# A change to a kernel

A Trainium2 kernel in Tile for eight cores. Each change is traced through the code before it is run; then its result is given, and at the end why.

## The inputs

From the reference program:

~~~python
kernel_name = 'mk_prb_d1_jaxref_r4_321df6'
_drawn_inputs = setup_float32
def setup_float32(seed: int=0):
    np.random.seed(seed)
    _w = jnp.asarray
    def _L0_attn_setup():
        import jax, jax.numpy as jnp
        import numpy as np
        NUM_HEADS = 16
        ROPE_BASE = 10000.0
        def _rotate_half(x):
            half = x.shape[-1] // 2
            x1, x2 = (x[..., :half], x[..., half:])
            return jnp.concatenate((-x2, x1), axis=-1)
        def _rope_cos_sin(seq_len, dim, dtype):
            inv_freq = 1.0 / ROPE_BASE ** (jnp.arange(0, dim, 2, dtype=jnp.float32) / dim)
            t = jnp.arange(seq_len, dtype=jnp.float32)
            freqs = jnp.einsum('i,j->ij', t, inv_freq)
            emb = jnp.concatenate((freqs, freqs), axis=-1)
            return (emb.astype(dtype), None)
        key = jax.random.key(0)
        k1, k2, k3 = jax.random.split(key, 3)
        B, S, D = (4, 256, 512)
        return {'hidden_states': jax.random.normal(k1, (B, S, D), dtype=jnp.float32), 'w_qkv': jax.random.normal(k2, (3 * D, D), dtype=jnp.float32) * 0.02, 'b_qkv': jax.random.normal(k3, (3 * D,), dtype=jnp.float32) * 0.02}
    _L0_attn_in = _L0_attn_setup()
    def _L0_ffn_setup():
        import jax, jax.numpy as jnp
        import numpy as np
        GROUP_SIZE = 64
        def ternary_quant(w_fp32, g=GROUP_SIZE):
            w = w_fp32.astype(jnp.bfloat16)
            w_g = w.reshape(-1, g)
            scale = jnp.clip(jnp.mean(jnp.abs(w_g), axis=-1, keepdims=True), 1e-08, None)
            q = jnp.clip(jnp.round(w_g / scale), -1, 1)
            w_hat = (q * scale).reshape(w.shape)
            return w + jax.lax.stop_gradient(w_hat - w)
        def rms_norm(x):
            eps = jnp.finfo(x.dtype).eps.astype(jnp.float32)
            xf = x.astype(jnp.float32)
            inv = jax.lax.rsqrt(jnp.mean(xf * xf, axis=-1, keepdims=True) + eps)
            return (xf * inv).astype(x.dtype)
        key = jax.random.key(0)
        k1, k2, k3 = jax.random.split(key, 3)
        B, S, D = (2, 512, 512)
        H = 4 * D
        x = jax.random.normal(k1, (B, S, D), dtype=jnp.float32).astype(jnp.bfloat16)
        w_gate_up = jax.random.normal(k2, (2 * H, D), dtype=jnp.float32) * 0.02
        w_proj = jax.random.normal(k3, (D, H), dtype=jnp.float32) * 0.02
        return {'x': x, 'w_gate_up': w_gate_up, 'w_proj': w_proj}
    _L0_ffn_in = _L0_ffn_setup()
    _d = {'L0_attn_hidden_states': _L0_attn_in['hidden_states'], 'L0_attn_w_qkv': _L0_attn_in['w_qkv'], 'L0_attn_b_qkv': _L0_attn_in['b_qkv'], 'L0_ffn_w_gate_up': _L0_ffn_in['w_gate_up'], 'L0_ffn_w_proj': _L0_ffn_in['w_proj']}
    _x0 = _d['L0_attn_hidden_states']
    _d['L0_attn_hidden_states'] = jax.random.normal(jax.random.fold_in(jax.random.key(0), 1), (1, 4096, 512), dtype=_x0.dtype)
    del _x0
    return _d
def setup_float32(seed=0):
    import zlib
    import numpy as np
    out = dict(_drawn_inputs(seed))
    spreads = {}
    factors = {'L0_attn_w_qkv': 2.983, 'L0_attn_b_qkv': 3.284}
    for name, (base, spread) in spreads.items():
        noise = np.random.default_rng([zlib.crc32(name.encode()), seed]).standard_normal(out[name].shape)
        drawn = base * np.exp(spread * noise) if base else spread * noise
        out[name] = jnp.asarray(drawn.astype(out[name].dtype))
    for name, factor in factors.items():
        out[name] = (out[name] * factor).astype(out[name].dtype)
    return out
def setup_inputs():
    return {k: jnp.asarray(v).astype(jnp.bfloat16) for k, v in setup_float32(0).items()}
~~~

## The kernel

This version passes the check below.

~~~python
import math
import numpy as np
import concourse.bass as bass
from concourse import mybir
F32 = mybir.dt.float32
BF = mybir.dt.bfloat16
I32 = mybir.dt.int32
ALU = mybir.AluOpType
ACT = mybir.ActivationFunctionType
AX = mybir.AxisListType
ENG = mybir.EngineType
GROUPS = [list(range(8))]
EIGHT = ("core_a", "core_b", "hbm")
S, D, HD = 4096, 512, 32
SCALE = 1.0 / math.sqrt(HD)
TOP = 86.0
PAIR_LIMIT = (TOP / SCALE) ** 2 * 0.97
VS = 2.0 ** -20
L_LOW, L_HIGH, L_FLOOR = VS * math.exp(-50.0), VS * math.exp(TOP - 0.5), 1e-32
MAGIC = 12582912.0
LN_EPS = 1e-5
RMS_EPS = float(np.finfo(np.float32).eps)
def input_shard_spec():
    return {
        "L0_attn_w_qkv": (EIGHT, None),
        "L0_attn_b_qkv": (EIGHT,),
        "L0_ffn_w_gate_up": (EIGHT, None),
        "L0_ffn_w_proj": (None, EIGHT),
    }
def rope_tables():
    inv = 1.0 / 10000.0 ** (np.arange(0, HD, 2, dtype=np.float32) / HD)
    ang = np.arange(S, dtype=np.float32)[None, :] * inv.astype(np.float32)[:, None]
    cos, sin = np.cos(ang), np.sin(ang)
    c = np.concatenate([cos, cos], 0)
    s = np.concatenate([-sin, sin], 0)
    return np.tile(c, (4, 1)).astype(np.float32), np.tile(s, (4, 1)).astype(np.float32)
def kernel(tc, ins, outs):
    import ml_dtypes
    nc = tc.nc
    x = ins["L0_attn_hidden_states"]
    wqkv, bqkv = ins["L0_attn_w_qkv"], ins["L0_attn_b_qkv"]
    wgu_in, wp_in = ins["L0_ffn_w_gate_up"], ins["L0_ffn_w_proj"]
    out = outs[0]
    cosn, sinn = rope_tables()
    cos_d = nc.inline_tensor(cosn.astype(ml_dtypes.bfloat16), name="rope_cos")
    sin_d = nc.inline_tensor(sinn.astype(ml_dtypes.bfloat16), name="rope_sin")
    id_d = nc.inline_tensor(np.eye(128).astype(ml_dtypes.bfloat16), name="ident")
    bones_d = nc.inline_tensor(np.kron(np.eye(4), np.ones((32, 1))).astype(ml_dtypes.bfloat16), name="bones")
    PSUM = bass.MemoryType.PSUM
    with (
        tc.tile_pool(name="const", bufs=1) as cp,
        tc.tile_pool(name="work", bufs=2) as wk,
        tc.tile_pool(name="pp", bufs=6) as ppool,
        tc.tile_pool(name="psS", bufs=3, space=PSUM) as psS,
        tc.tile_pool(name="psV", bufs=1, space=PSUM) as psV,
        tc.tile_pool(name="psF", bufs=1, space=PSUM) as psF,
        tc.tile_pool(name="scratch", bufs=1, space=bass.MemoryType.DRAM) as dp,
    ):
        xT = [cp.tile([128, 8, 4, 128], BF, name=f"xT{i}") for i in range(4)]
        orecv = [xT[s // 2][:, 4 * (s % 2):4 * (s % 2) + 4].rearrange("p r k t -> p (r k t)").rearrange("p (r f) -> p r f", r=8)
                 for s in range(8)]
        wgu = cp.tile([128, 4, 8, 4, 128], BF, name="wgu")
        wp = cp.tile([128, 8, 2, 512], BF, name="wp")
        frecv = [cp.tile([128, 8, 64], BF, name=f"frecv{i}") for i in range(4)]
        fsend = [cp.tile([128, 8, 64], BF, name=f"fsend{i}") for i in range(4)]
        QK = cp.tile([128, S], BF, name="QK")
        KQ = cp.tile([128, S], BF, name="KQ")
        V = cp.tile([128, 32, 2, 33], BF, name="V")
        hT = cp.tile([128, 16, 512], BF, name="hT")
        xn, gu_raw, gu_q, guT = (hT[:, 4 * a:4 * a + 4, :] for a in range(4))
        mine = cp.tile([128, 4, 4, 128], BF, name="mine")
        xt = cp.tile([128, 4, 512], BF, name="xt")
        attn = cp.tile([128, 8, 256], BF, name="attn")
        qk_d = dp.tile([128, S], BF, name="qk_d")
        wp_raw = cp.tile([128, 4, 256], BF, name="wp_raw")
        wp_q = cp.tile([128, 4, 256], BF, name="wp_q")
        wpT = cp.tile([128, 2, 512], BF, name="wpT")
        ident = cp.tile([128, 128], BF, name="ident")
        bones = cp.tile([128, 4], BF, name="bones")
        wq_raw = cp.tile([128, 512], BF, name="wq_raw")
        wv_raw = cp.tile([64, 512], BF, name="wv_raw")
        wA = cp.tile([128, 4, 128], BF, name="wA")
        wV = cp.tile([128, 4, 64], BF, name="wV")
        bqk = cp.tile([128, 1], BF, name="bqk")
        bcol = cp.tile([128, 1], F32, name="bcol")
        bv = cp.tile([1, 64], BF, name="bv")
        bvrow = cp.tile([1, 512], BF, name="bvrow")
        mhalf = cp.tile([128, 4], F32, name="mhalf")
        cmask = cp.tile([128, 2, 128], F32, name="cmask")
        onesrow = cp.tile([1, 128], BF, name="onesrow")
        ones32 = cp.tile([128, 128], F32, name="ones32")
        ssacc = cp.tile([128, 512], F32, name="ssacc")
        rr = cp.tile([128, 4], F32, name="rr")
        rstd = cp.tile([128, 4], F32, name="rstd")
        kp = cp.tile([128, 2], F32, name="kp")
        run = cp.tile([128, 1], F32, name="run")
        lall = cp.tile([128, 64], F32, name="lall")
        gfin = cp.tile([128, 1], F32, name="gfin")
        cnt = cp.tile([128, 1], I32, name="cnt")
        order = tc.manual_schedule(engines={ENG.PE, ENG.Activation, ENG.SP})
        order.__enter__()
        early = tc.manual_schedule(engines={ENG.DVE, ENG.Pool})
        early.__enter__()
        pid = nc.sync.partition_id()
        nc.gpsimd.memset(mhalf[:], -0.5)
        x4 = x[0].rearrange("(i t) c -> t i c", i=4)
        nc.sync.dma_start(out=xt[:, 0, :], in_=x4[bass.ds(pid * 128, 128), 0, :])
        nc.sync.dma_start(out=xt[:, 1:4, :], in_=x4[bass.ds(pid * 128, 128), 1:4, :])
        nc.scalar.dma_start(out=ident[:], in_=id_d[:, :])
        wsrc = wqkv[:, :].rearrange("(h t d) c -> t h d c", h=2, t=3)
        for t in range(2):
            nc.scalar.dma_start(out=wq_raw[64 * t:64 * t + 64, :], in_=wsrc[t])
        nc.scalar.dma_start(out=wv_raw[:], in_=wsrc[2])
        cs = [None] * 4
        def load_cs(i):
            cs[i] = wk.tile([128, 2, 1024], BF, name="cs")
            nc.sync.dma_start(out=cs[i][:, 0, :], in_=cos_d[:, 1024 * i:1024 * i + 1024])
            nc.sync.dma_start(out=cs[i][:, 1, :], in_=sin_d[:, 1024 * i:1024 * i + 1024])
        with nc.allow_non_contiguous_dma(reason="bias columns"):
            bsrc = bqkv[:].rearrange("(h t d) -> t h d", h=2, t=3)
            for t in range(2):
                nc.gpsimd.dma_start(out=bqk[64 * t:64 * t + 64, :], in_=bsrc[t].unsqueeze(2))
            nc.gpsimd.dma_start(out=bv[:].rearrange("p (h d) -> p h d", h=2), in_=bsrc[2].unsqueeze(0))
        load_cs(0)
        warm = cp.tile([1, 1], F32, name="warm")
        nc.vector.memset(warm[:], 0.0)
        nc.scalar.activation(warm[:], warm[:], ACT.Exp)
        nc.vector.memset(onesrow[:], 1.0)
        nc.vector.memset(ones32[:], 1.0)
        nc.vector.memset(kp[:], 0.0)
        nc.vector.memset(run[:], 0.0)
        nc.vector.memset(gfin[:], 1.0)
        coll = tc.collective(
            replica_groups=GROUPS, sems=21,
            shared_outs=[*(t[:] for t in xT), wgu[:], wp[:], *(t[:] for t in frecv)])
        with coll as cc:
            def gather(sem, dst, src, dst_tile):
                inc = cc.remote_dma_broadcast_einops(dst, src, remote_sem=cc.sems[sem], repeat="R p f -> S p R f")
                cc.wait_inc(cc.sems[sem], inc, acquire=[dst_tile])
            tq = psS.tile([128, 4, 128], BF, name="tq", tag="S")
            for kd in range(4):
                nc.tensor.transpose(tq[:, kd, :], wq_raw[:, 128 * kd:128 * kd + 128], ident[:])
            tv = psS.tile([128, 4, 64], BF, name="tv", tag="S")
            for kd in range(4):
                nc.tensor.transpose(tv[:, kd, :], wv_raw[:, 128 * kd:128 * kd + 128], ident[0:64, 0:64])
            nc.scalar.copy(wA[:], tq[:])
            nc.scalar.activation(wV[:], tv[:], ACT.Copy, scale=VS)
            mvs = []
            def ln_stats(i):
                st = wk.tile([128, 6], F32, name="st")
                mv = wk.tile([128, 2], F32, name="mv", bufs=4)
                nc.vector.bn_stats(st[:], xt[:, i, :])
                nc.vector.bn_aggr(mv[:], st[:])
                nc.vector.tensor_scalar(mv[:, 1:2], mv[:, 1:2], LN_EPS, None, op0=ALU.add)
                nc.gpsimd.tensor_tensor(rstd[:, i:i + 1], mv[:, 1:2], mhalf[:, 0:1], op=ALU.pow)
                mvs.append(mv)
            def ln_apply(i):
                nc.vector.tensor_scalar(xn[:, i, :], xt[:, i, :], mvs[i][:, 0:1], rstd[:, i:i + 1],
                                        op0=ALU.subtract, op1=ALU.mult)
                tp = psS.tile([128, 4, 128], BF, name="tp", tag="S")
                for kd in range(4):
                    nc.tensor.transpose(tp[:, kd, :], xn[:, i, 128 * kd:128 * kd + 128], ident[:])
                nc.scalar.copy(mine[:, i, :, :], tp[:])
            def send_x(i):
                gather(i, xT[i][:].rearrange("p r k t -> p r (k t)"), mine[:, i, :, :].rearrange("p k t -> p (k t)"), xT[i][:])
            quant = {}
            def quant_a(key, raw, qt, n):
                g = n // 64
                src = raw.rearrange("p (g e) -> p g e", e=64)
                sc = cp.tile([128, g], F32, name=f"sc{key}")
                scb = cp.tile([128, g], BF, name=f"scb{key}")
                inv = cp.tile([128, g], F32, name=f"inv{key}")
                nc.vector.tensor_reduce(sc[:], src, axis=AX.X, op=ALU.add, apply_absolute_value=True)
                nc.vector.tensor_scalar(scb[:], sc[:], 1.0 / 64, 1e-8, op0=ALU.mult, op1=ALU.max)
                nc.vector.reciprocal(inv[:], scb[:])
                q = qt.rearrange("p (g e) -> p g e", e=64)
                nc.gpsimd.tensor_tensor(q, src, inv[:].unsqueeze(2).to_broadcast([128, g, 64]), op=ALU.mult)
                quant[key] = (qt, q, scb, g)
            def quant_b(key):
                qt, q, scb, g = quant[key]
                nc.vector.tensor_scalar(qt, qt, MAGIC, MAGIC, op0=ALU.add, op1=ALU.subtract)
                nc.vector.tensor_scalar(qt, qt, 1.0, -1.0, op0=ALU.min, op1=ALU.max)
                nc.gpsimd.tensor_tensor(q, q, scb[:].unsqueeze(2).to_broadcast([128, g, 64]), op=ALU.mult)
            def gu_send(m):
                tw = psF.tile([128, 4, 128], BF, name="tw", tag="F")
                for kd in range(4):
                    nc.tensor.transpose(tw[:, kd, :], gu_q[:, m, 128 * kd:128 * kd + 128], ident[:])
                dst = guT[:, m, :].rearrange("p (k t) -> p k t", k=4)
                nc.vector.tensor_copy(dst, tw[:])
                gather(4 + m, wgu[:, m].rearrange("p r k t -> p r (k t)"), guT[:, m, :], wgu[:, m])
            def wp_send():
                for hb in range(2):
                    tw = psF.tile([128, 4, 128], BF, name="tw", tag="F")
                    for m in range(4):
                        nc.tensor.transpose(tw[:, m, :], wp_q[:, m, 128 * hb:128 * hb + 128], ident[:])
                    nc.vector.tensor_copy(wpT[:, hb, :], tw[:].rearrange("p m t -> p (m t)"))
                gather(8, wp[:].rearrange("p r k t -> p r (k t)"), wpT[:].rearrange("p k t -> p (k t)"), wp[:])
            raws, qbs, sqs, mxs, shs, t1s, qks = {}, {}, {}, {}, {}, {}, {}
            def qk_mm(j, pool, tag, on_act=False):
                i, r0 = j // 2, 4 * (j % 2)
                if j % 2 == 0:
                    qbs[i] = wk.tile([128, 1024], BF, name="qb")
                    sqs[i] = wk.tile([128, 1024], BF, name="sq")
                    shs[i] = wk.tile([128, 1024], BF, name="sh", bufs=1)
                    t1s[i] = wk.tile([128, 1024], BF, name="t1", bufs=1)
                    raws[i] = wk.tile([128, 1024], BF, name="raw")
                c = slice(512 * (j % 2), 512 * (j % 2) + 512)
                ps = pool.tile([128, 512], F32, name="ps", tag=tag)
                for kd in range(4):
                    nc.tensor.matmul(ps[:], wA[:, kd, :], xT[i][:, r0:r0 + 4, kd, :], start=kd == 0, stop=kd == 3)
                if on_act:
                    nc.scalar.activation(qbs[i][:, c], ps[:], ACT.Identity, bias=bcol[:, 0:1])
                    nc.scalar.activation(sqs[i][:, c], ps[:], ACT.Square, bias=bcol[:, 0:1])
                else:
                    nc.vector.tensor_scalar(qbs[i][:, c], ps[:], bcol[:, 0:1], None, op0=ALU.add)
            def square(i, c0, c1):
                nc.gpsimd.tensor_tensor(sqs[i][:, c0:c1], qbs[i][:, c0:c1], qbs[i][:, c0:c1], op=ALU.mult)
            def rope_cos(i, c0, c1, eng):
                eng.tensor_tensor(t1s[i][:, c0:c1], qbs[i][:, c0:c1], cs[i][:, 0, c0:c1], op=ALU.mult)
            def rope_sh(i, c0, c1):
                nc.vector.stream_shuffle(shs[i][:, c0:c1], qbs[i][:, c0:c1], [(a + 16) % 32 for a in range(32)])
            def rope_sin(i, c0, c1):
                nc.vector.tensor_tensor(shs[i][:, c0:c1], shs[i][:, c0:c1], cs[i][:, 1, c0:c1], op=ALU.mult)
            def rope_add(i, c0, c1):
                dst = QK[:, c0:c1] if (i, c0) == (0, 0) else raws[i][:, c0:c1]
                nc.vector.tensor_tensor(dst, t1s[i][:, c0:c1], shs[i][:, c0:c1], op=ALU.add)
                if c1 == 1024:
                    if i + 2 < 4:
                        load_cs(i + 2)
                    if i == 0:
                        nc.sync.dma_start(out=qk_d[:, 0:512], in_=QK[:, 0:512])
                        nc.sync.dma_start(out=qk_d[:, 512:1024], in_=raws[0][:, 512:1024])
                        nc.sync.dma_start(out=wp_raw[:], in_=wp_in[:, :].rearrange("(m p) c -> p m c", p=128))
                    else:
                        nc.sync.dma_start(out=qk_d[:, 1024 * i:1024 * i + 1024], in_=raws[i][:])
            def swap(sl, eng):
                if eng is nc.scalar:
                    nc.scalar.copy(KQ[0:64, sl], QK[64:128, sl])
                    nc.scalar.copy(KQ[64:128, sl], QK[0:64, sl])
                else:
                    eng.tensor_copy(KQ[0:64, sl], QK[64:128, sl])
                    eng.tensor_copy(KQ[64:128, sl], QK[0:64, sl])
            def v_chunk(i, pool, tag, on_act=False):
                ps = pool.tile([128, 8, 64], F32, name="ps", tag=tag)
                nc.tensor.matmul(ps[:].rearrange("p r f -> p (r f)"), onesrow[:], bvrow[:], start=True, stop=False, skip_group_check=True)
                for r in range(8):
                    for kd in range(4):
                        nc.tensor.matmul(ps[:, r, :], xT[i][:, r, kd, :], wV[:, kd, :], start=False, stop=kd == 3, skip_group_check=True)
                dst, src = V[:, 8 * i:8 * i + 8, :, 0:32], ps[:].rearrange("p r (h d) -> p r h d", h=2)
                if on_act:
                    nc.scalar.copy(dst, src)
                else:
                    nc.vector.tensor_copy(dst, src)
            gates = {}
            def norm1(j):
                i = j // 2
                ps = psF.tile([4, 512], F32, name="ps", tag="F")
                nc.tensor.matmul(ps[:], bones[:], sqs[i][:, 512 * (j % 2):512 * (j % 2) + 512], start=True, stop=True)
                if j % 2 == 0:
                    mxs[i] = wk.tile([4, 8], BF, name="mx")
                b0 = 4 * (j % 2)
                nc.vector.tensor_reduce(mxs[i][:, b0:b0 + 4], ps[:].rearrange("p (b t) -> p b t", b=4), axis=AX.X, op=ALU.max)
            def norm2(i):
                n = 8
                ps = psF.tile([128, 4, n], F32, name="ps", tag="F")
                row = wk.tile([128, 4, n], F32, name="row")
                pre = wk.tile([128, 2, n + 1], F32, name="pre")
                pr = wk.tile([128, 2, n], F32, name="pr")
                rm = wk.tile([128, 1], F32, name="rm")
                gt = cp.tile([128, 1], F32, name=f"gt{i}")
                gates[i] = gt
                for a in range(4):
                    nc.tensor.matmul(ps[:, a, :], ident[0:4, a:a + 1].to_broadcast([4, 128]), mxs[i][:], start=True, stop=True)
                nc.vector.tensor_copy(row[:], ps[:])
                nc.vector.tensor_copy(pre[:, :, 0], kp[:])
                for h in range(2):
                    k = row[:, 2 + h, :]
                    nc.vector.tensor_tensor_scan(pre[:, h, 1:n + 1], k, k, kp[:, h:h + 1], op0=ALU.max, op1=ALU.max)
                nc.vector.tensor_tensor(pr[:], row[:, 0:2, :], pre[:, :, 0:n], op=ALU.mult)
                nc.vector.tensor_copy(kp[:], pre[:, :, n])
                nc.vector.tensor_reduce(rm[:], pr[:].rearrange("p h b -> p (h b)"), axis=AX.X, op=ALU.max)
                nc.vector.tensor_tensor(run[:], run[:], rm[:], op=ALU.max)
                nc.vector.tensor_scalar(gt[:], run[:], PAIR_LIMIT, None, op0=ALU.is_le)
            def gate_qk(i, c0, c1, eng):
                sl = slice(1024 * i + c0, 1024 * i + c1)
                raw = raws[i][:, c0:c1]
                nc.vector.tensor_scalar(QK[:, sl], raw, gates[i][:], None, op0=ALU.mult)
                eng.tensor_copy(KQ[0:64, sl], QK[64:128, sl])
                eng.tensor_copy(KQ[64:128, sl], QK[0:64, sl])
            gates_m1 = {}
            def ffn_gate(k):
                m, r = k // 4, k % 4
                ps = psF.tile([128, 512], F32, name="ps", tag="F")
                for kd in range(4):
                    nc.tensor.matmul(ps[:], wgu[:, m, r, kd, :], mine[:, :, kd, :], start=kd == 0, stop=kd == 3)
                gc = wk.tile([128, 512], F32, name="gc")
                nc.vector.tensor_copy(gc[:], ps[:])
                gates_m1[k] = gc
            def ffn_act(k):
                gc = gates_m1[k]
                th = wk.tile([128, 512], F32, name="th")
                nc.scalar.activation(th[:], gc[:], ACT.Tanh, scale=0.5)
                m1 = th
                nc.vector.scalar_tensor_tensor(m1[:], th[:], 1.0, gc[:], op0=ALU.add, op1=ALU.mult)
                gates_m1[k] = m1
            def ffn_up(k):
                m, r = k // 4, k % 4
                hi = 4 * r + m
                ps = psF.tile([128, 512], F32, name="ps", tag="F")
                for kd in range(4):
                    nc.tensor.matmul(ps[:], wgu[:, m, 4 + r, kd, :], mine[:, :, kd, :], start=kd == 0, stop=kd == 3)
                nc.vector.scalar_tensor_tensor(hT[:, hi, :], gates_m1[k][:], 0.5, ps[:], op0=ALU.mult, op1=ALU.mult)
                if k == 0:
                    nc.gpsimd.tensor_tensor(ssacc[:], hT[:, hi, :], hT[:, hi, :], op=ALU.mult)
                else:
                    hsq = wk.tile([128, 512], F32, name="hsq")
                    nc.gpsimd.tensor_tensor(hsq[:], hT[:, hi, :], hT[:, hi, :], op=ALU.mult)
                    nc.gpsimd.tensor_tensor(ssacc[:], ssacc[:], hsq[:], op=ALU.add)
            def ffn_ss():
                ps = psS.tile([128, 4], F32, name="ss", tag="S")
                for tt in range(4):
                    nc.tensor.matmul(ps[:, tt:tt + 1], ssacc[:, 128 * tt:128 * tt + 128], ones32[:, 0:1], start=True, stop=True)
                ssm = wk.tile([128, 4], F32, name="ssm")
                nc.vector.tensor_scalar(ssm[:], ps[:], 1.0 / 2048, RMS_EPS, op0=ALU.mult, op1=ALU.add)
                nc.gpsimd.tensor_tensor(rr[:], ssm[:], mhalf[:], op=ALU.pow)
            proj_ps = {}
            def ffn_proj(tt, part):
                if part == 0:
                    proj_ps[tt] = psF.tile([128, 512], F32, name="ps", tag="F")
                ps = proj_ps[tt]
                for m in range(4 * part, 4 * part + 4):
                    nc.tensor.matmul(ps[:], hT[:, m, 128 * tt:128 * tt + 128], wp[:, m // 2, m % 2, :], start=m == 0, stop=m == 15)
                if part == 3:
                    nc.vector.scalar_tensor_tensor(fsend[tt][:], ps[:].rearrange("p (s f) -> p s f", s=8), rr[:, tt:tt + 1],
                                                   xt[:, tt, :].rearrange("p (s f) -> p s f", s=8), op0=ALU.mult, op1=ALU.add)
                    inc = cc.remote_dma_broadcast_einops(frecv[tt][:], fsend[tt][:], remote_sem=cc.sems[9 + tt], rearrange="R p S f -> S p R f")
                    cc.wait_inc(cc.sems[9 + tt], inc, acquire=[frecv[tt][:]])
            units = []
            for s in range(8):
                units += [(s, "A", 4 * s), (s, "B", 4 * s + 1), (s, "C", 4 * s + 2)]
                units += [(s, "full", kb) for kb in range(4 * s)]
            n_units = len(units)
            last = {u[0]: n for n, u in enumerate(units)}
            probs = {}
            def segs(u):
                s, kind, kb = u
                if kind in ("full", "A"):
                    return [(kb, 0, 0)]
                if kind == "B":
                    return [(kb, 1, 0), (kb + 2, 3, 384)]
                return [(kb, 2, 0)]
            def scores(ns, after_first=None):
                tiles = {}
                for n in ns:
                    u = units[n]
                    s = u[0]
                    g = 64 * (n % 2)
                    kt, qt = (KQ, QK) if g == 0 else (QK, KQ)
                    ps = psS.tile([128, 2, 512], F32, name="sc", tag="S")
                    tiles[n] = ps
                    for h in range(2):
                        p0 = g + 32 * h
                        for kb, qb, col in segs(u):
                            w = 128 * (4 - qb)
                            nc.tensor.matmul(ps[:, h, col:col + w], kt[p0:p0 + 32, 128 * kb:128 * kb + 128],
                                             qt[p0:p0 + 32, 512 * s + 128 * qb:512 * s + 512],
                                             start=True, stop=True, tile_position=(p0, 0))
                for n in ns:
                    u = units[n]
                    ps = tiles[n]
                    if u[1] != "full":
                        with tc.high_priority(offset=80):
                            for kb, qb, col in segs(u):
                                blk = ps[:, :, col:col + 128]
                                nc.vector.scalar_tensor_tensor(blk, blk, TOP / SCALE, cmask[:], op0=ALU.min, op1=ALU.add)
                                w = 128 * (4 - qb)
                                if s == 0 and w > 128:
                                    rest = ps[:, :, col + 128:col + w]
                                    nc.vector.tensor_scalar(rest, rest, TOP / SCALE, None, op0=ALU.min)
                    P = ppool.tile([128, 2, 512], BF, name="P")
                    w = 256 if u[1] == "C" else 512
                    nc.scalar.activation(P[:, :, 0:w], ps[:, :, 0:w], ACT.Exp, scale=SCALE)
                    probs[n] = P
                    if after_first is not None:
                        after_first()
                        after_first = None
            acc = {}
            def pv(n):
                u = units[n]
                s = u[0]
                P = probs.pop(n)
                first = s not in acc
                if first:
                    acc[s] = psV.tile([128, 4, 2, 33], F32, name="acc")
                a = acc[s]
                done = n == last[s]
                for kb, qb0, col in segs(u):
                    for h in range(2):
                        for qb in range(qb0, 4):
                            c = col + 128 * (qb - qb0)
                            nc.tensor.matmul(a[:, qb, h, :], P[:, h, c:c + 128], V[:, kb, h, :],
                                             start=first, stop=(done and h == 1 and qb == 3), skip_group_check=True)
                            first = False
                if s == 7 and u[1] == "C":
                    nc.vector.tensor_copy(lall[:, 56:64].rearrange("p (q h) -> p q h", q=4), a[:, :, :, 32])
                if done:
                    av = wk.tile([128, 4, 2, 33], F32, name="av")
                    with tc.high_priority(offset=120):
                        nc.vector.tensor_copy(av[:], a[:])
                    l = av[:, :, :, 32]
                    if s < 7:
                        nc.vector.tensor_copy(lall[:, 8 * s:8 * s + 8].rearrange("p (q h) -> p q h", q=4), l)
                    rl = wk.tile([128, 4, 2, 1], F32, name="rl")
                    nc.vector.tensor_scalar(rl[:, :, :, 0], l, L_FLOOR, None, op0=ALU.max)
                    nc.vector.reciprocal(rl[:], rl[:])
                    if s == 7:
                        nc.vector.tensor_scalar(rl[:], rl[:], gfin[:], None, op0=ALU.mult)
                    nc.vector.tensor_tensor(attn[:, s, :].rearrange("p (q h d) -> p q h d", q=4, h=2), av[:, :, :, 0:32],
                                            rl[:].to_broadcast([128, 4, 2, 32]), op=ALU.mult)
            def flag():
                lm = wk.tile([128, 2], F32, name="lm")
                nc.vector.tensor_reduce(lm[:, 0:1], lall[:], axis=AX.X, op=ALU.min)
                nc.vector.tensor_reduce(lm[:, 1:2], lall[:], axis=AX.X, op=ALU.max)
                nc.vector.tensor_scalar(lm[:, 0:1], lm[:, 0:1], L_LOW, None, op0=ALU.is_lt)
                nc.vector.tensor_scalar(lm[:, 1:2], lm[:, 1:2], L_HIGH, None, op0=ALU.is_gt)
                nv = wk.tile([1, 1], F32, name="nv")
                nc.vector.tensor_scalar(nv[:], run[0:1, :], PAIR_LIMIT, None, op0=ALU.is_gt)
                ps = psF.tile([128, 1], F32, name="ps", tag="F")
                nc.tensor.matmul(ps[:], ones32[:], lm[:, 0:1], start=True, stop=False)
                nc.tensor.matmul(ps[:], ones32[:], lm[:, 1:2], start=False, stop=False)
                nc.tensor.matmul(ps[:], ones32[0:1, :], nv[:], start=False, stop=True)
                nc.vector.tensor_copy(cnt[:], ps[:])
                nc.vector.tensor_scalar(gfin[:], ps[:], 0.5, None, op0=ALU.is_lt)
            def safe_path():
                qa = hT[0:32].rearrange("p (h a) b -> p h (a b)", h=2)
                ka = wp[0:32].rearrange("p (h a) k b -> p h (a k b)", h=2)
                flat = wgu[:].rearrange("p m r k t -> p (m r k t)")
                sc = flat[:, 0:8192].bitcast(F32)
                P = flat[:, 8192:12288]
                PT = flat[:, 12288:16384].rearrange("p (k t) -> p k t", k=32)
                for h in range(2):
                    nc.sync.dma_start(out=qa[:, h, :], in_=qk_d[32 * h:32 * h + 32, :])
                    nc.sync.dma_start(out=ka[:, h, :], in_=qk_d[64 + 32 * h:96 + 32 * h, :])
                kidx = mine[:].rearrange("p i k t -> p (i k t)").bitcast(F32)
                mk = xt[:].rearrange("p i c -> p (i c)").bitcast(F32)
                qidx = wk.tile([128, 4], F32, name="qidx", bufs=1)
                nc.gpsimd.iota(kidx, pattern=[[1, 1024]], base=0, channel_multiplier=0, allow_small_or_imprecise_dtypes=True)
                nc.gpsimd.iota(qidx[:], pattern=[[-1024, 4]], base=0, channel_multiplier=1, allow_small_or_imprecise_dtypes=True)
                av_ = attn[:].rearrange("p s f -> p (s f)")
                with tc.For_i(0, 32, 1) as qb:
                    for h in range(2):
                        p0 = 32 * h
                        for c in range(4):
                            ps = psS.tile([128, 2, 512], F32, name="sc", tag="S")
                            for e in range(2):
                                k0 = 1024 * c + 512 * e
                                nc.tensor.matmul(ps[:, e, :], qa[:, h, bass.ds(qb * 128, 128)], ka[:, h, k0:k0 + 512], start=True, stop=True)
                            nc.vector.tensor_scalar(mk, kidx, qidx[:, c:c + 1], -1e30, op0=ALU.is_gt, op1=ALU.mult)
                            nc.vector.scalar_tensor_tensor(sc[:, 1024 * c:1024 * c + 1024], ps[:].rearrange("p e f -> p (e f)"), SCALE,
                                                           mk, op0=ALU.mult, op1=ALU.add)
                        mxr = wk.tile([128, 1], F32, name="mxr")
                        nc.vector.tensor_reduce(mxr[:], sc, axis=AX.X, op=ALU.max)
                        nc.vector.tensor_scalar(mxr[:], mxr[:], -1.0, None, op0=ALU.mult)
                        nc.scalar.activation(P, sc, ACT.Exp, bias=mxr[:])
                        for c in range(4):
                            tp = psS.tile([128, 8, 128], BF, name="tp", tag="S")
                            for e in range(8):
                                nc.tensor.transpose(tp[:, e, :], P[:, 1024 * c + 128 * e:1024 * c + 128 * e + 128], ident[:])
                            nc.vector.tensor_copy(PT[:, 8 * c:8 * c + 8, :], tp[:])
                        o = psF.tile([128, 33], F32, name="o", tag="F")
                        for k in range(32):
                            nc.tensor.matmul(o[:], PT[:, k, :], V[:, k, h, :], start=k == 0, stop=k == 31)
                        rl = wk.tile([128, 1], F32, name="rlf")
                        nc.vector.reciprocal(rl[:], o[:, 32:33])
                        nc.vector.tensor_scalar(av_[:, bass.ds(qb * 64 + p0, 32)], o[:, 0:32], rl[:], None, op0=ALU.mult)
                    nc.vector.tensor_scalar(qidx[:], qidx[:], 128.0, None, op0=ALU.add)
                nc.vector.tensor_tensor(frecv[3][:, 4:8, :], frecv[3][:, 4:8, :], attn[:, 7, :].rearrange("p (q f) -> p q f", q=4), op=ALU.add)
            def finish(s):
                i, r0 = s // 2, 4 * (s % 2)
                fin = wk.tile([128, 256], BF, name="fin", bufs=5)
                nc.vector.tensor_tensor(fin[:].rearrange("p (q f) -> p q f", q=4), attn[:, s, :].rearrange("p (q f) -> p q f", q=4),
                                        frecv[i][:, r0:r0 + 4, :], op=ALU.add)
                gather(12 + 1 + s, orecv[s], fin[:], orecv[s])
            def store(s):
                with nc.allow_non_contiguous_dma(reason="128-byte runs"):
                    for qb in range(4):
                        r = 512 * s + 128 * qb
                        nc.sync.dma_start(out=out[0, r:r + 128, :].rearrange("p (r f) -> p r f", r=8),
                                          in_=orecv[s][:, :, 64 * qb:64 * qb + 64])
            scratch = psS.tile([128, 512], F32, name="scratch", tag="S")
            def qa_(m):
                quant_a(f"g{m}", gu_raw[:, m, :], gu_q[:, m, :], 512)
            touch = dp.tile([2, 8], BF, name="touch")
            ln_stats(0)
            nc.gpsimd.memset(V[:, :, :, 32:33], VS)
            nc.gpsimd.memset(cmask[:], 0.0)
            nc.gpsimd.affine_select(out=cmask[:], in_=cmask[:], pattern=[[0, 2], [1, 128]], compare_op=ALU.is_ge,
                                    fill=-1.0e5, base=0, channel_multiplier=-1)
            ln_apply(0)
            ln_stats(1)
            send_x(0)
            nc.sync.dma_start(out=touch[0:1, :], in_=mine[0:1, 0, 0, 0:8])
            nc.sync.dma_start(out=bones[:], in_=bones_d[:, :])
            load_cs(1)
            ln_stats(2)
            ln_apply(1)
            send_x(1)
            ln_stats(3)
            ln_apply(2)
            nc.vector.tensor_copy(bcol[:], bqk[:])
            nc.vector.tensor_scalar(bvrow[:].rearrange("p (r f) -> p r f", r=8), bv[:].unsqueeze(1).to_broadcast([1, 8, 64]), VS, None, op0=ALU.mult)
            ln_apply(3)
            send_x(2)
            for _ in range(4):
                nc.tensor.matmul(scratch[:], ident[:], mine[:, 0, :, :], start=True, stop=True)
            send_x(3)
            qk_mm(0, psS, "S", True)
            qk_mm(1, psS, "S", True)
            rope_cos(0, 0, 512, nc.vector)
            rope_sh(0, 0, 512)
            rope_sin(0, 0, 512)
            rope_add(0, 0, 512)
            nc.sync.dma_start(out=touch[1:2, :], in_=QK[0:1, 0:8])
            nc.sync.dma_start(out=gu_raw, in_=wgu_in[:, :].rearrange("(m p) c -> p m c", p=128))
            swap(slice(0, 512), nc.vector)
            rope_cos(0, 512, 1024, nc.vector)
            v_chunk(0, psS, "S", True)
            scores([0, 1])
            rope_sh(0, 512, 1024)
            rope_sin(0, 512, 1024)
            rope_add(0, 512, 1024)
            early.__exit__(None, None, None)
            norm1(0)
            norm1(1)
            qa_(0)
            quant_b("g0")
            norm2(0)
            scores([2])
            gate_qk(0, 512, 1024, nc.vector)
            qk_mm(2, psF, "F", True)
            pv(0)
            pv(1)
            rope_sh(1, 0, 512)
            rope_cos(1, 0, 512, nc.vector)
            qk_mm(3, psF, "F", True)
            rope_sin(1, 0, 512)
            rope_add(1, 0, 512)
            norm1(2)
            rope_sh(1, 512, 1024)
            rope_cos(1, 512, 1024, nc.vector)
            qa_(1)
            def step1():
                norm1(3)
                rope_sin(1, 512, 1024)
                rope_add(1, 512, 1024)
                quant_b("g1")
                qa_(2)
            def step2():
                norm2(1)
                gate_qk(1, 0, 1024, nc.vector)
            def step3():
                quant_b("g2")
                qa_(3)
            def step4():
                quant_b("g3")
            main = {}
            aux = {}
            seq = []
            def qk_pair(i, part):
                if part == 0:
                    qk_mm(2 * i, psF, "F")
                    square(i, 0, 512)
                else:
                    qk_mm(2 * i + 1, psF, "F")
                    square(i, 512, 1024)
                    rope_sh(i, 0, 1024)
                    rope_cos(i, 0, 1024, nc.vector)
            def gate_pair(i):
                gate_qk(i, 0, 1024, nc.gpsimd)
            aux[1] = [step1]
            aux[2] = [step2]
            aux[3] = [step3]
            aux[4] = [step4]
            f = lambda a, b: [f"f{k}" for k in range(a, b)]
            plan = (["v1", "v2", "v3", "q4", "q5"] + f(0, 6) + ["q6", "q7"] + f(6, 10) + [""] + f(10, 16)
                    + ["p0", "p1", "p2", "p3"])
            for tok in plan:
                if not tok:
                    seq.append(("", 0, lambda: None))
                elif tok[0] == "p":
                    if tok == "p0":
                        aux.setdefault(len(seq) + 3, []).append(ffn_ss)
                    for part in range(4):
                        seq.append(("p", 0, lambda tt=int(tok[1]), part=part: ffn_proj(tt, part)))
                elif tok[0] == "q":
                    j = int(tok[1])
                    seq.append(("qk", j, lambda j=j: qk_pair(j // 2, j % 2)))
                elif tok[0] == "v":
                    seq.append(("v", int(tok[1]), lambda i=int(tok[1]): v_chunk(i, psF, "F")))
                else:
                    k = int(tok[1:])
                    seq.append(("gate", k, lambda k=k: ffn_gate(k)))
                    seq.append(("up", k, lambda k=k: ffn_up(k)))
            first_b = 1
            for a, (kind, j, f) in enumerate(seq):
                b = first_b + a
                main[b] = (kind, j, f)
                if kind == "qk" and j % 2:
                    i = j // 2
                    aux.setdefault(b + 1, []).append(lambda i=i: rope_sin(i, 0, 1024))
                    aux.setdefault(b + 1, []).append(lambda j=j: norm1(j - 1))
                    aux.setdefault(b + 2, []).append(lambda i=i: rope_add(i, 0, 1024))
                    aux.setdefault(b + 2, []).append(lambda j=j: norm1(j))
                    aux.setdefault(b + 3, []).append(lambda i=i: norm2(i))
                    aux.setdefault(b + 4, []).append(lambda i=i: gate_pair(i))
            aux.setdefault(2, []).append(lambda: gu_send(0))
            aux.setdefault(5, []).append(lambda: gu_send(1))
            aux.setdefault(7, []).append(lambda: gu_send(2))
            aux.setdefault(8, []).append(lambda: gu_send(3))
            aux.setdefault(14, []).append(wp_send)
            aux.setdefault(5, []).append(lambda: quant_a("p", wp_raw[:].rearrange("p m c -> p (m c)"), wp_q[:].rearrange("p m c -> p (m c)"), 1024))
            aux.setdefault(8, []).append(lambda: quant_b("p"))
            end_main = first_b + len(seq)
            pairs = [[2 * a + 1, 2 * a + 2] for a in range(1, (n_units + 1) // 2)]
            pairs = [[n for n in p if n < n_units] for p in pairs]
            queue = [2]
            checked = False
            sent = 0
            stored = 0
            pend_act = None
            flag_b = None
            for b, ns in enumerate(pairs, start=1):
                if pend_act is not None:
                    scores(ns, lambda k=pend_act: ffn_act(k))
                    pend_act = None
                else:
                    scores(ns)
                for f in aux.get(b, []):
                    f()
                for n in queue:
                    pv(n)
                    if units[n][0] == 7 and units[n][1] == "C":
                        flag_b = max(b + 1, end_main)
                queue = ns
                if b in main:
                    kind, j, f = main[b]
                    f()
                    if kind == "gate":
                        pend_act = j
                if flag_b == b:
                    flag()
                if not checked and flag_b is not None and b > flag_b and b >= end_main:
                    checked = True
                    cv = nc.values_load(cnt[0:1, 0:1], min_val=0, max_val=1000)
                    with tc.If(cv > 0):
                        safe_path()
                if checked and sent < 7:
                    finish(sent)
                    sent += 1
                    if sent - stored > 1:
                        store(stored)
                        stored += 1
            for n in queue:
                pv(n)
            while sent < 8:
                finish(sent)
                sent += 1
            while stored < 8:
                store(stored)
                stored += 1
            order.__exit__(None, None, None)
~~~

## The check

Each version is built for the chip and then run in the instruction-level simulator with its race detector on. The run must end, and the outputs must be finite and agree with the reference within bounds. A version can fail by a data race, a semaphore race, a deadlock, NaN or inf, wrong values, a read of memory that it has not written, or a refusal by the build. The simulator fills memory that was never written with NaN and refuses most reads of bytes that still belong to an earlier tile. Tile gives a tile its slot at its first write; tiles of one tag take their slots in the order in which the code first writes them, while other ready work may be reordered; a deadlock over slots is found when the kernel is built.

## Change 1, to the kernel above

~~~diff
--- before.py
+++ after.py
@@ -186,15 +186,17 @@
                 for kd in range(4):
                     nc.tensor.transpose(tw[:, kd, :], gu_q[:, m, 128 * kd:128 * kd + 128], ident[:])
                 dst = guT[:, m, :].rearrange("p (k t) -> p k t", k=4)
-                nc.vector.tensor_copy(dst, tw[:])
+                with tc.high_priority(offset=100):
+                    nc.vector.tensor_copy(dst, tw[:])
                 gather(4 + m, wgu[:, m].rearrange("p r k t -> p r (k t)"), guT[:, m, :], wgu[:, m])
-            def wp_send():
-                for hb in range(2):
-                    tw = psF.tile([128, 4, 128], BF, name="tw", tag="F")
-                    for m in range(4):
-                        nc.tensor.transpose(tw[:, m, :], wp_q[:, m, 128 * hb:128 * hb + 128], ident[:])
+            def wp_send(hb):
+                tw = psF.tile([128, 4, 128], BF, name="tw", tag="F")
+                for m in range(4):
+                    nc.tensor.transpose(tw[:, m, :], wp_q[:, m, 128 * hb:128 * hb + 128], ident[:])
+                with tc.high_priority(offset=100):
                     nc.vector.tensor_copy(wpT[:, hb, :], tw[:].rearrange("p m t -> p (m t)"))
-                gather(8, wp[:].rearrange("p r k t -> p r (k t)"), wpT[:].rearrange("p k t -> p (k t)"), wp[:])
+                if hb:
+                    gather(8, wp[:].rearrange("p r k t -> p r (k t)"), wpT[:].rearrange("p k t -> p (k t)"), wp[:])
             raws, qbs, sqs, mxs, shs, t1s, qks = {}, {}, {}, {}, {}, {}, {}
             def qk_mm(j, pool, tag, on_act=False):
                 i, r0 = j // 2, 4 * (j % 2)
@@ -212,7 +214,8 @@
                     nc.scalar.activation(qbs[i][:, c], ps[:], ACT.Identity, bias=bcol[:, 0:1])
                     nc.scalar.activation(sqs[i][:, c], ps[:], ACT.Square, bias=bcol[:, 0:1])
                 else:
-                    nc.vector.tensor_scalar(qbs[i][:, c], ps[:], bcol[:, 0:1], None, op0=ALU.add)
+                    with tc.high_priority(offset=100):
+                        nc.vector.tensor_scalar(qbs[i][:, c], ps[:], bcol[:, 0:1], None, op0=ALU.add)
             def square(i, c0, c1):
                 nc.gpsimd.tensor_tensor(sqs[i][:, c0:c1], qbs[i][:, c0:c1], qbs[i][:, c0:c1], op=ALU.mult)
             def rope_cos(i, c0, c1, eng):
@@ -259,7 +262,8 @@
                 if j % 2 == 0:
                     mxs[i] = wk.tile([4, 8], BF, name="mx")
                 b0 = 4 * (j % 2)
-                nc.vector.tensor_reduce(mxs[i][:, b0:b0 + 4], ps[:].rearrange("p (b t) -> p b t", b=4), axis=AX.X, op=ALU.max)
+                with tc.high_priority(offset=100):
+                    nc.vector.tensor_reduce(mxs[i][:, b0:b0 + 4], ps[:].rearrange("p (b t) -> p b t", b=4), axis=AX.X, op=ALU.max)
             def norm2(i):
                 n = 8
                 ps = psF.tile([128, 4, n], F32, name="ps", tag="F")
@@ -271,7 +275,8 @@
                 gates[i] = gt
                 for a in range(4):
                     nc.tensor.matmul(ps[:, a, :], ident[0:4, a:a + 1].to_broadcast([4, 128]), mxs[i][:], start=True, stop=True)
-                nc.vector.tensor_copy(row[:], ps[:])
+                with tc.high_priority(offset=100):
+                    nc.vector.tensor_copy(row[:], ps[:])
                 nc.vector.tensor_copy(pre[:, :, 0], kp[:])
                 for h in range(2):
                     k = row[:, 2 + h, :]
@@ -294,7 +299,8 @@
                 for kd in range(4):
                     nc.tensor.matmul(ps[:], wgu[:, m, r, kd, :], mine[:, :, kd, :], start=kd == 0, stop=kd == 3)
                 gc = wk.tile([128, 512], F32, name="gc")
-                nc.vector.tensor_copy(gc[:], ps[:])
+                with tc.high_priority(offset=100):
+                    nc.vector.tensor_copy(gc[:], ps[:])
                 gates_m1[k] = gc
             def ffn_act(k):
                 gc = gates_m1[k]
@@ -309,7 +315,8 @@
                 ps = psF.tile([128, 512], F32, name="ps", tag="F")
                 for kd in range(4):
                     nc.tensor.matmul(ps[:], wgu[:, m, 4 + r, kd, :], mine[:, :, kd, :], start=kd == 0, stop=kd == 3)
-                nc.vector.scalar_tensor_tensor(hT[:, hi, :], gates_m1[k][:], 0.5, ps[:], op0=ALU.mult, op1=ALU.mult)
+                with tc.high_priority(offset=100):
+                    nc.vector.scalar_tensor_tensor(hT[:, hi, :], gates_m1[k][:], 0.5, ps[:], op0=ALU.mult, op1=ALU.mult)
                 if k == 0:
                     nc.gpsimd.tensor_tensor(ssacc[:], hT[:, hi, :], hT[:, hi, :], op=ALU.mult)
                 else:
@@ -482,11 +489,10 @@
                                         frecv[i][:, r0:r0 + 4, :], op=ALU.add)
                 gather(12 + 1 + s, orecv[s], fin[:], orecv[s])
             def store(s):
-                with nc.allow_non_contiguous_dma(reason="128-byte runs"):
-                    for qb in range(4):
-                        r = 512 * s + 128 * qb
-                        nc.sync.dma_start(out=out[0, r:r + 128, :].rearrange("p (r f) -> p r f", r=8),
-                                          in_=orecv[s][:, :, 64 * qb:64 * qb + 64])
+                ot = hT[:, 4 * (s % 4):4 * (s % 4) + 4, :]
+                nc.vector.tensor_copy(ot.rearrange("p q (r f) -> p q r f", r=8), orecv[s].rearrange("p r (q f) -> p q r f", q=4))
+                nc.sync.dma_start(out=out[0, 512 * s:512 * s + 512, :].rearrange("(q p) c -> p q c", q=4),
+                                  in_=ot)
             scratch = psS.tile([128, 512], F32, name="scratch", tag="S")
             def qa_(m):
                 quant_a(f"g{m}", gu_raw[:, m, :], gu_q[:, m, :], 512)
@@ -617,7 +623,8 @@
             aux.setdefault(5, []).append(lambda: gu_send(1))
             aux.setdefault(7, []).append(lambda: gu_send(2))
             aux.setdefault(8, []).append(lambda: gu_send(3))
-            aux.setdefault(14, []).append(wp_send)
+            aux.setdefault(13, []).append(lambda: wp_send(0))
+            aux.setdefault(15, []).append(lambda: wp_send(1))
             aux.setdefault(5, []).append(lambda: quant_a("p", wp_raw[:].rearrange("p m c -> p (m c)"), wp_q[:].rearrange("p m c -> p (m c)"), 1024))
             aux.setdefault(8, []).append(lambda: quant_b("p"))
             end_main = first_b + len(seq)
@@ -640,7 +647,7 @@
                 for n in queue:
                     pv(n)
                     if units[n][0] == 7 and units[n][1] == "C":
-                        flag_b = max(b + 1, end_main)
+                        flag_b = b + 1
                 queue = ns
                 if b in main:
                     kind, j, f = main[b]
~~~

### Trace

1. Hunks in order.
 - `gu_send`: DVE eviction of `tw` (psF, tag "F") to guT gains `high_priority`.
 - `wp_send(hb)`: one `tw` per call, copy to `wpT[:, hb, :]`; the gather on sems[8] runs only for hb=1.
 - `qk_mm`, `norm1`, `norm2`, `ffn_gate`, `ffn_up`: the DVE read of the psF tile gains `high_priority`.
 - `store(s)`: four strided DMAs from orecv[s] become a DVE copy into a four-row block of hT and one DMA to `out`.
 - aux: wp_send at 14 becomes wp_send(0) at 13 and wp_send(1) at 15.
 - `flag_b = max(b + 1, end_main)` becomes `flag_b = b + 1`. This moves `flag()`, which uses a psF tile with tag "F", `cnt` and `gfin`.

2. Priorities. After `early.__exit__`, DVE is free to be reordered, while PE, Activation and SP remain under `order`. Does a raised eviction cross a dependency? Each wrapped instruction reads a psF tile written by PE matmuls, so it remains behind those writes, and a priority only chooses among ready work. Tag slots such as `gc`, `mx` and `row` are still first written in code order. Operands and engines are unchanged. The suspicion closes on `with tc.high_priority(offset=100):` wrapping one existing DVE instruction each time.

3. The split `wp_send`. Who writes `wp_q` before b=13? `quant_a("p", ...)` is in aux[5] and `quant_b("p")` in aux[8]; both precede it in the code, under that name. Call 0 writes wpT[:, 0, :] and call 1 writes wpT[:, 1, :], and the gather then sends both: `if hb: gather(8, ...)`. The lambda passes a literal, so no late binding arises. There is still one increment and one wait on sems[8].
 Is a psF tile open at b=13 or b=15? aux runs before `main[b]`. The seq entries there are in the f0..f5 block (b=6..17), and each of `ffn_gate` and `ffn_up` opens and drains its own psF tile in one call. Each `tw` is also drained within its own call. The first reader of wp is p0, much later. Closed.

4. `store(s)` values. ot[p, q, 64r+f] = orecv[p, r, 64q+f], and the DMA puts ot[p, q, c] in row 512s+128q+p. The old code put orecv[s][p, r, 64qb+f] in row 512s+128qb+p, column 64r+f. The two agree. The DVE access has partition plus three free dimensions, in SBUF on both sides, bf16. The DMA's SBUF side takes partitions from dim 0 and its last dimension is contiguous.
 Slots: s=0 and s=4 share hT rows 0..3, so the copy for s=4 must wait for the DMA of s=0. Both touch the same tile hT, so Tile's WAR tracking orders them. The last projection reads of hT come before any store in the code, as does `safe_path`, which uses hT as `qa`. Those are tracked accesses to the same tile as well. The copy reads orecv[s] after the gather that declares `acquire=[dst_tile]`. Closed.

5. The move of `flag()`; numbers first. Units per s are 3 + 4s, so n_units = 24 + 4·28 = 136. Those with s<7 number 21 + 84 = 105, so (7,A) is n=105, (7,B) is 106 and (7,C) is 107.
 `pairs` holds [2a+1, 2a+2] for a=1..67 and b equals a. First pair: b=1, [3,4]. Middle pair: b=53, [107,108]. Last pair: b=67, [135].
 pv runs one step later from `queue`, so pv(107) is emitted at b=54. The new line therefore gives flag_b = 55.

6. Which main step is at b=55? Length of seq: v1..v3 give 3, q4 and q5 give 2, f0..f5 give 12, q6 and q7 give 2, f6..f9 give 8, the blank gives 1, f10..f15 give 12 and p0..p3 give 16. The total is 56. With `first_b = 1`, end_main = 57.
 The first 40 entries fill b=1..40. p0 takes 41..44, p1 45..48, p2 49..52 and p3 53..56. Hence b=53 is ffn_proj(3,0), 54 is (3,1), 55 is (3,2) and 56 is (3,3).
 The old expression gave max(55, 57) = 57, after the whole of p3.

7. Question: is a psF tile open when `flag()` runs at b=55? `ffn_proj` executes `proj_ps[tt] = psF.tile([128, 512], F32, name="ps", tag="F")` at part 0, b=53, and that tile gets its slot at the first matmul there. Parts 0, 1 and 2 accumulate m=0..11 by b=55. Its only reader is under `if part == 3:`, after m=12..15 at b=56.
 Within b=55, `f()` (part 2) runs, then `if flag_b == b: flag()`. Inside `flag`, `ps = psF.tile([128, 1], F32, name="ps", tag="F")` is first written by `nc.tensor.matmul(ps[:], ones32[:], lm[:, 0:1], start=True, stop=False)`.

8. Is a second slot available? The pool is `tc.tile_pool(name="psF", bufs=1, space=PSUM)` and both tiles have tag "F", so one slot serves both. PSUM is also full: psS has 3 tiles of 4 KiB (6 banks), psV one bank and psF one bank, which makes 8.
 The flag tile must wait for the release of proj_ps[3], and the release depends on all of its accessors, including the part 3 matmuls and the `scalar_tensor_tensor` into fsend[3].

9. Could PE run part 3 first? `order = tc.manual_schedule(engines={ENG.PE, ENG.Activation, ENG.SP})` is exited only at the end, so PE follows code order. The flag's three matmuls at b=55 precede the m=12..15 matmuls at b=56 on PE. Flag's first matmul waits for the slot; the slot waits for part 3; part 3 stands behind flag's matmul on PE. That is a cycle. Even with PE free, first writes of one tag go in code order, and the open tile would still need its later accessors placed ahead of flag. The priorities concern DVE only and cannot break it.

10. Remaining effects. The `checked` condition `b > flag_b and b >= end_main` would become true at b=57 instead of 58, with finish(0..6) at b=57..63 and finish(7) after the loop; that closes. The lall columns for s=6 are written at last[6], n=104, before flag, and columns 56:64 at b=54. All the columns would be written. `gfin` is written before pv of the last s=7 unit reads it.

11. Forecast. The store rewrite, the split wp_send and the priorities close. The flag placement does not: at b=55 it asks for the only psF slot in the middle of p3's accumulation, ahead on PE of the matmuls that would free it. The cycle follows from fixed loop counts and is the same on every schedule, so the build should report a deadlock over slots before any simulation.

Verdict before the run: it deadlocks (chance of passing: 3 in 100).

### Result

The version deadlocked.

~~~text
concourse.bass_interp.DeadlockException: Deadlock detected!
Tile ps_2670 (needed by I-2671, InstMatmult from kernel.py::436) is waiting for a slot of tag 'F' of pool 'psF' (bufs=1); all of that tag's slots are held by ps_2601.
If the tiles on a line above must be live at the same time, raise bufs= for their tag or give some of them another tag.
Core 0, ins I-2672, InstMatmult from kernel.py::437 deadlocked waiting for instruction I-2671, InstMatmult from kernel.py::436 to start in instruction I-2672
Core 0, ins I-2673, InstMatmult from kernel.py::438 deadlocked waiting for instruction I-2672, InstMatmult from kernel.py::437 to start in instruction I-2673
Core 0, ins I-2674, InstTensorCopy from kernel.py::439 deadlocked waiting for instruction I-2673, InstMatmult from kernel.py::438 to complete in instruction I-2674
Core 0, ins I-2675, InstTensorScalarPtr from kernel.py::440 deadlocked waiting for instruction I-2674, InstTensorCopy from kernel.py::439 to start in instruction I-2675
Core 0, ins I-2677, InstMatmult from kernel.py::372 deadlocked waiting for instruction I-2673, InstMatmult from kernel.py::438 to start in instruction I-2677
Core 0, ins I-2678, InstMatmult from kernel.py::372 deadlocked waiting for instruction I-2677, InstMatmult from kernel.py::372 to start in instruction I-2678
Core 0, ins I-2680, InstMatmult from kernel.py::372 deadlocked waiting for instruction I-2678, InstMatmult from kernel.py::372 to start in instruction I-2680
Core 0, ins I-2681, InstMatmult from kernel.py::372 deadlocked waiting for instruction I-2680, InstMatmult from
~~~

## Trying a fix

Steps 7 to 9 found this fault. `ps_2670` is the tile in `flag()`, first written by I-2671; `ps_2601`, holding the only 'F' slot, is `proj_ps[3]`. The `kernel.py::372` matmuls from I-2677 on are its part 3, behind I-2673. Flag needs a slot outside psF.

~~~diff
--- before.py
+++ after.py
@@ -433,5 +433,5 @@
                 nv = wk.tile([1, 1], F32, name="nv")
                 nc.vector.tensor_scalar(nv[:], run[0:1, :], PAIR_LIMIT, None, op0=ALU.is_gt)
-                ps = psF.tile([128, 1], F32, name="ps", tag="F")
+                ps = psS.tile([128, 1], F32, name="ps", tag="S")
                 nc.tensor.matmul(ps[:], ones32[:], lm[:, 0:1], start=True, stop=False)
                 nc.tensor.matmul(ps[:], ones32[:], lm[:, 1:2], start=False, stop=False)
~~~

Tag "S" has three slots. At b=55 every earlier holder is a score tile whose Exp already stands before `flag()` in code, so a slot frees without part 3. The flag tile is released by the writes of `cnt` and `gfin`, which need only earlier results. It fits a 4 KiB slot, so PSUM stays at 8 banks. What remains is a hidden fault in the `store` rewrite or in `finish(0)` at b=57; both traced clean. Chance of passing: 85 in 100.

The patched version passed the check.

The run confirms that flag's tile in tag "S" removes the wait; the patched version was not run on a chip. The fault is cured and the change kept whole. The flag tile now competes with score tiles for three slots. Moving `flag()` after part 3 would also do, so psF need not be left.

Two other statements need correcting. The `kernel.py::372` lines are not part 3: line 372 is `nc.tensor.matmul(ps[:, h, col:col + w], ...` in `scores`, and part 3 follows those matmuls. Nor was "every earlier holder" a score tile: `tq`, `scratch` and `ss` also held tag "S", but were finished with by then.

## Why change 1 failed

The deciding rule is slot reuse under a fixed PE order: a tile on a one-slot tag must not be first written inside the accumulation of another tile of that tag when the rest of that accumulation comes later on the same ordered engine. It comes from `bufs=1`, from `manual_schedule` and from the reported slot wait. Before the change, `max(..., end_main)` protected these lines: it put `flag()` at b=57, after the last projection's tile had been read out.

On a chip. The build stops while the instructions are being ordered, so no program exists and nothing reaches a chip.

The trace in hindsight. The forecast was right. Steps 5 to 9 decided it, and their counts hold. The failing result confirms the slot wait of step 8 directly; the cycle that step 9 builds on it rests on the code's PE order. The patched version keeps the store rewrite, the split `wp_send`, the raised priorities and the earlier flag, so its pass agrees with the closings of steps 2, 3, 4 and 10 for this check, though no run tested any of those hunks alone. No second fault showed once the first was gone.

To carry over. When a call moves earlier in a manually ordered schedule, list the tiles open at its new place. The new tile's first write deadlocks if every slot of its tag is held by a tile with an access still to come that must itself wait for that write, through the data or through the fixed order of an engine.
